# Two-deep expert pipeline for the tail sequences: borrowed PSUM banks and SBUF scratch, low-part split moved from Pool to DVE

A Trainium2 kernel in raw Bass, reviewed for correctness before it was run.

## The reference

~~~python
import numpy as np
import jax
import jax.numpy as jnp
def _softmax(x, axis=-1):
    return jax.nn.softmax(x, axis=axis)
def _gelu(x):
    return jax.nn.gelu(x, approximate=True)
def _silu(x):
    return jax.nn.silu(x)
def _sigmoid(x):
    return jax.nn.sigmoid(x)
def _layernorm(x, axis=-1, eps=1e-05):
    m = jnp.mean(x, axis=axis, keepdims=True)
    v = jnp.var(x, axis=axis, keepdims=True)
    return (x - m) / jnp.sqrt(v + eps)
def _scatter_add(tgt, idx, src, axis=0):
    return tgt.at[idx].add(src)
def _segment_sum(src, seg, n):
    return jax.ops.segment_sum(src, seg, n)
kernel_name = 'mk_seq_postln_d1_jaxref_r8_8a362b'
def setup_inputs(seed: int=0):
    np.random.seed(seed)
    _w = jnp.asarray
    def _L0_attn_setup():
        import jax, jax.numpy as jnp
        import numpy as np
        import math
        N_HEAD = 16
        K_SPARSE = 64
        key = jax.random.key(seed)
        ks = jax.random.split(key, 12)
        B, T, C = (1, 256, 128)
        s = 0.02
        return {'x': jax.random.normal(ks[0], (B, T, C), jnp.float32), 'Wq': jax.random.normal(ks[1], (C, C), jnp.float32) * s, 'bq': jax.random.normal(ks[2], (C,), jnp.float32) * s, 'Wk': jax.random.normal(ks[3], (C, C), jnp.float32) * s, 'bk': jax.random.normal(ks[4], (C,), jnp.float32) * s, 'Wv': jax.random.normal(ks[5], (C, C), jnp.float32) * s, 'bv': jax.random.normal(ks[6], (C,), jnp.float32) * s, 'Wo': jax.random.normal(ks[7], (C, C), jnp.float32) * s, 'bo': jax.random.normal(ks[8], (C,), jnp.float32) * s, 'Wks': jax.random.normal(ks[9], (C,), jnp.float32) * s, 'bks': jax.random.normal(ks[10], (), jnp.float32) * s}
    _L0_attn_in = _L0_attn_setup()
    def _L0_ffn_setup():
        import jax, jax.numpy as jnp
        import numpy as np
        DIM = 128
        HIDDEN = 128
        NUM_EXPERTS = 8
        TOP_K = 2
        key = jax.random.key(seed)
        ks = jax.random.split(key, 8)
        std = 0.02
        x = jax.random.normal(ks[0], (2, 128, DIM), dtype=jnp.float32)
        gate_w = jax.random.normal(ks[1], (NUM_EXPERTS, DIM), dtype=jnp.float32) * std
        w1 = jax.random.normal(ks[2], (NUM_EXPERTS, DIM, HIDDEN), dtype=jnp.float32) * std
        w2 = jax.random.normal(ks[3], (NUM_EXPERTS, HIDDEN, DIM), dtype=jnp.float32) * std
        w3 = jax.random.normal(ks[4], (NUM_EXPERTS, DIM, HIDDEN), dtype=jnp.float32) * std
        w1s = jax.random.normal(ks[5], (1, DIM, HIDDEN), dtype=jnp.float32) * std
        w2s = jax.random.normal(ks[6], (1, HIDDEN, DIM), dtype=jnp.float32) * std
        w3s = jax.random.normal(ks[7], (1, DIM, HIDDEN), dtype=jnp.float32) * std
        return {'x': x, 'gate_w': gate_w, 'w1': w1, 'w2': w2, 'w3': w3, 'w1s': w1s, 'w2s': w2s, 'w3s': w3s}
    _L0_ffn_in = _L0_ffn_setup()
    _d = {'L0_attn_x': _L0_attn_in['x'], 'L0_attn_Wq': _L0_attn_in['Wq'], 'L0_attn_bq': _L0_attn_in['bq'], 'L0_attn_Wk': _L0_attn_in['Wk'], 'L0_attn_bk': _L0_attn_in['bk'], 'L0_attn_Wv': _L0_attn_in['Wv'], 'L0_attn_bv': _L0_attn_in['bv'], 'L0_attn_Wo': _L0_attn_in['Wo'], 'L0_attn_bo': _L0_attn_in['bo'], 'L0_attn_Wks': _L0_attn_in['Wks'], 'L0_attn_bks': _L0_attn_in['bks'], 'L0_ffn_gate_w': _L0_ffn_in['gate_w'], 'L0_ffn_w1': _L0_ffn_in['w1'], 'L0_ffn_w2': _L0_ffn_in['w2'], 'L0_ffn_w3': _L0_ffn_in['w3'], 'L0_ffn_w1s': _L0_ffn_in['w1s'], 'L0_ffn_w2s': _L0_ffn_in['w2s'], 'L0_ffn_w3s': _L0_ffn_in['w3s']}
    _x0 = _d['L0_attn_x']
    _d['L0_attn_x'] = jax.random.normal(jax.random.fold_in(jax.random.key(seed), 1), (16, 512, 128), dtype=_x0.dtype)
    del _x0
    return _d
def reference(L0_attn_x, L0_attn_Wq, L0_attn_bq, L0_attn_Wk, L0_attn_bk, L0_attn_Wv, L0_attn_bv, L0_attn_Wo, L0_attn_bo, L0_attn_Wks, L0_attn_bks, L0_ffn_gate_w, L0_ffn_w1, L0_ffn_w2, L0_ffn_w3, L0_ffn_w1s, L0_ffn_w2s, L0_ffn_w3s):
    def _L0_attn_ref(x, Wq, bq, Wk, bk, Wv, bv, Wo, bo, Wks, bks):
        import jax, jax.numpy as jnp
        import numpy as np
        import math
        N_HEAD = 16
        K_SPARSE = 64
        B, T, C = x.shape
        nh = N_HEAD
        hs = C // nh
        k_val = min(K_SPARSE, T)
        q = (x @ Wq.T + bq).reshape(B, T, nh, hs).transpose(0, 2, 1, 3)
        k = (x @ Wk.T + bk).reshape(B, T, nh, hs).transpose(0, 2, 1, 3)
        v = (x @ Wv.T + bv).reshape(B, T, nh, hs).transpose(0, 2, 1, 3)
        key_scores = x @ Wks + bks
        pos = jnp.arange(T)
        causal = pos[None, :] <= pos[:, None]
        masked = jnp.where(causal[None], key_scores[:, None, :], -jnp.inf)
        _, top_k_idx = jax.lax.top_k(masked, k_val)
        top_k_idx = jnp.minimum(top_k_idx, pos[None, :, None])
        bi = jnp.arange(B)[:, None, None, None]
        hi = jnp.arange(nh)[None, :, None, None]
        gi = top_k_idx[:, None, :, :]
        sparse_k = k[bi, hi, gi]
        sparse_v = v[bi, hi, gi]
        scale = 1.0 / math.sqrt(hs)
        logits = jnp.einsum('bhtd,bhtkd->bhtk', q, sparse_k) * scale
        probs = jax.nn.softmax(logits, axis=-1)
        out = jnp.einsum('bhtk,bhtkd->bhtd', probs, sparse_v)
        out = out.transpose(0, 2, 1, 3).reshape(B, T, C)
        return out @ Wo.T + bo
    def _L0_ffn_ref(x, gate_w, w1, w2, w3, w1s, w2s, w3s):
        import jax, jax.numpy as jnp
        import numpy as np
        DIM = 128
        HIDDEN = 128
        NUM_EXPERTS = 8
        TOP_K = 2
        bs, slen, dim = x.shape
        xt = x.reshape(bs * slen, dim)
        logits = xt @ gate_w.T
        scores = jax.nn.softmax(logits.astype(jnp.float32), axis=1).astype(x.dtype)
        top_scores, sel = jax.lax.top_k(scores, TOP_K)
        sel_flat = sel.reshape(-1)
        order = jnp.argsort(sel_flat, stable=True)
        top_scores_sorted = top_scores.reshape(-1)[order]
        token_idx = order // TOP_K
        eid = sel_flat[order]
        routed_in = xt[token_idx] * top_scores_sorted[:, None]
        out_routed = jnp.zeros_like(routed_in)
        for e in range(NUM_EXPERTS):
            m = (eid == e)[:, None]
            xe = jnp.where(m, routed_in, 0.0)
            h = jax.nn.silu(xe @ w1[e]) * (xe @ w3[e])
            out_routed = out_routed + jnp.where(m, h @ w2[e], 0.0)
        hs = jax.nn.silu(xt @ w1s[0]) * (xt @ w3s[0])
        out = hs @ w2s[0]
        out = out.at[token_idx].add(out_routed)
        return out.reshape(bs, slen, dim)
    x = L0_attn_x
    x = _layernorm(x + _L0_attn_ref(x, L0_attn_Wq, L0_attn_bq, L0_attn_Wk, L0_attn_bk, L0_attn_Wv, L0_attn_bv, L0_attn_Wo, L0_attn_bo, L0_attn_Wks, L0_attn_bks), axis=-1)
    x = _layernorm(x + _L0_ffn_ref(x, L0_ffn_gate_w, L0_ffn_w1, L0_ffn_w2, L0_ffn_w3, L0_ffn_w1s, L0_ffn_w2s, L0_ffn_w3s), axis=-1)
    return x
_drawn_inputs = setup_inputs
def setup_inputs(seed=0):
    import zlib
    import numpy as np
    out = dict(_drawn_inputs(seed))
    spreads = {}
    factors = {'L0_attn_Wq': 8.0,
     'L0_attn_bq': 8.0,
     'L0_attn_Wk': 8.0,
     'L0_attn_bk': 8.0,
     'L0_attn_Wv': 4.318,
     'L0_attn_bv': 8.0,
     'L0_attn_Wo': 3.986,
     'L0_attn_bo': 2.682,
     'L0_attn_Wks': 7.166,
     'L0_ffn_gate_w': 8.0,
     'L0_ffn_w1': 8.0,
     'L0_ffn_w2': 8.0,
     'L0_ffn_w3': 8.0,
     'L0_ffn_w1s': 8.0,
     'L0_ffn_w2s': 8.0,
     'L0_ffn_w3s': 8.0}
    for name, (base, spread) in spreads.items():
        noise = np.random.default_rng([zlib.crc32(name.encode()), seed]).standard_normal(out[name].shape)
        drawn = base * np.exp(spread * noise) if base else spread * noise
        out[name] = jnp.asarray(drawn.astype(out[name].dtype))
    for name, factor in factors.items():
        out[name] = (out[name] * factor).astype(out[name].dtype)
    return out
~~~

## The kernel before

This version passed the check below.

Parts that the change does not touch are left out, as marked.

~~~python
from contextlib import ExitStack
import numpy as np
import concourse.bass as bass
from concourse import mybir
ALU = mybir.AluOpType
ACT = mybir.ActivationFunctionType
F32 = mybir.dt.float32
BF16 = mybir.dt.bfloat16
F32R = mybir.dt.float32r
AX_X = mybir.AxisListType.X
P = 128
B, T, C = 16, 512, 128
HEADS = 16
HS = C // HEADS
KEEP = 64
QB = 64
NBLK = T // QB
NCAND = NBLK - 1
EXPERTS = 8
NE = EXPERTS + 1
HIDDEN = 128
TILES = T // P
SCALE = 1.0 / HS ** 0.5
EPS = 1e-5
MASKED = -1e30
KVS = 2 * C + 1
PAIRS = HEADS // 2
GRP = 4
SHARED = EXPERTS
ORDER = [SHARED] + list(range(EXPERTS))
FIRST_PARTS = [("seen", P), ("future", P), ("future0", P)]
CONST_PARTS = [("ident", P), ("before", P),
# ... lines 33 to 52 left out
def post_ln_layer(nc, x, x_t, wq_t, bq, w_kvs, b_kvs, wo_t, bo, gate_t, w1, w3, w2, consts, first_consts, out):
    gate_dram = nc.dram_tensor("gate_dram", (2, EXPERTS, T), F32, kind="Internal").ap()
    with ExitStack() as ctx:
        def sb(name, shape, dt=F32):
            return ctx.enter_context(nc.sbuf_tensor(name, shape, dt))
        def bank(name):
            return ctx.enter_context(nc.psum_tensor(name, [P, 512], F32))
        def sem(name):
            return ctx.enter_context(nc.semaphore(name))
# ... lines 62 to 80 left out
        gate_w = sb("gate_w", [P, EXPERTS])
        w_hi = sb("w_hi", [P, 2, NE, HIDDEN], F32R)
        w_lo = sb("w_lo", [P, 2, NE, HIDDEN], F32R)
        w2_sb = sb("w2_sb", [P, NE, C])
        xt_sb = sb("xt_sb", [P, 2, T])
        xn_sb = sb("xn_sb", [P, 2, TILES, C])
        q_sb = sb("q_sb", [P, T])
        q_hi = sb("q_hi", [P, 2, T], F32R)
        q_lo = sb("q_lo", [P, 2, T], F32R)
        qbd_hi = sb("qbd_hi", [P, NBLK, HEADS, QB], F32R)
        qbd_lo = sb("qbd_lo", [P, NBLK, HEADS, QB], F32R)
        qbd_bf = sb("qbd_bf", [P, 2, HEADS, QB], BF16)
        kvs = sb("kvs", [P, NCAND, KVS])
        vals = sb("vals", [P, NCAND, 2, C])
        kt = sb("kt", [P, P])
        kt_hi = sb("kt_hi", [P, NCAND, P], F32R)
        kt_lo = sb("kt_lo", [P, NCAND, P], F32R)
        kt_bf = sb("kt_bf", [P, NCAND, P], BF16)
        ties = sb("ties", [P, P])
        beats = sb("beats", [P, P], BF16)
        wins = sb("wins", [P, 1])
        perm = sb("perm", [P, KEEP])
        mask = sb("mask", [P, NBLK, P], BF16)
        rowmax = sb("rowmax", [P, 2, PAIRS])
        maxmask = sb("maxmask", [P, 2, 4, P], BF16)
        probs = sb("probs", [P, 2, HEADS, QB])
        rden = sb("rden", [P, 2, QB])
        attn = sb("attn", [P, 2, 2, QB])
        z1 = sb("z1", [P, TILES, C])
        stats = sb("stats", [P, TILES, 6])
        mv = sb("mv", [P, TILES, 2])
        rstd = sb("rstd", [P, TILES])
        eps = sb("eps", [P, TILES])
        var = sb("var", [P, TILES])
        var2 = sb("var2", [P, TILES])
        minus_half = sb("minus_half", [P, TILES])
        x1 = sb("x1", [P, 2, TILES, C])
        x1t = sb("x1t", [P, 2, T])
        lmax = sb("lmax", [P, TILES])
        lsub = sb("lsub", [P, TILES, EXPERTS])
        lexp = sb("lexp", [P, TILES, EXPERTS])
        lsum = sb("lsum", [P, TILES])
        linv = sb("linv", [P, TILES])
        score = sb("score", [P, TILES, EXPERTS])
        better = sb("better", [P, TILES, EXPERTS, EXPERTS])
        equal = sb("equal", [P, TILES, EXPERTS, EXPERTS])
        rank8 = sb("rank8", [P, TILES, EXPERTS])
        gate = sb("gate", [P, TILES, EXPERTS])
        gate_rows = sb("gate_rows", [EXPERTS, T])
        gate_b = sb("gate_b", [P, EXPERTS, T])
        xe = sb("xe", [P, T])
        x_hi = sb("x_hi", [P, 2, T], F32R)
        x_lo = sb("x_lo", [P, 2, T], F32R)
        tanh_g = sb("tanh_g", [P, T])
        gated = tanh_g
        hid = sb("hid", [P, 2, T])
        z2 = sb("z2", [P, TILES, C])
        n_in, n_first = 2 * NE * HIDDEN, sum(w for _, w in FIRST_PARTS)
        gate_space = gate_b[:].rearrange("p e t -> p (e t)")
        w_in = gate_space[:, 0:n_in].rearrange("p (w e h) -> p w e h", w=2, e=NE)
        wo_in = gate_space[:, n_in:n_in + C]
        first_table = gate_space[:, n_in + C:n_in + C + n_first]
        for i, (n, w) in enumerate(FIRST_PARTS):
            tables[n] = first_table[:, i * P:i * P + w]
        stats2 = sb("stats2", [P, TILES, 6])
        mv2 = sb("mv2", [P, TILES, 2])
        rstd2 = sb("rstd2", [P, TILES])
        y_sb = sb("y_sb", [P, 2, TILES, C])
        bank_a = bank("bank_a")
        bank_b = bank("bank_b")
        bank_kv = bank("bank_kv")
        bank_o = bank("bank_o")
        bank_m = bank("bank_m")
        bank_g = bank("bank_g")
        bank_u = bank("bank_u")
        bank_f = bank("bank_f")
        first_in = sem("first_in")
# ... lines 158 to 230 left out
        y_last_ready = sem("y_last_ready")
        xe_ready = sem("xe_ready")
        x_lo_ready = sem("x_lo_ready")
        N_FIRST, N_WEIGHTS = 6, 7
        N_MASKED = 2 * NBLK
        PART = NBLK // 2
        QBD_DMAS = HEADS
        GATES_FIRST = 2
        def wait(eng, s, count):
            if not (isinstance(count, int) and count <= 0):
                eng.wait_ge(s, count)
        class Seq:
            def __init__(self, n, half, d=0):
                self.n, self.half = n + (half + d) // 2, (half + d) % 2
                self.b = 2 * self.n + self.half
        LOOP_FROM, LOOP_TO = 2, B - 2
        def steps(eng, step):
            def peeled(b):
                step(b // 2, b % 2, lambda d: 0 <= b + d < B)
            for b in range(LOOP_FROM):
                peeled(b)
            with eng.Fori(0, (LOOP_TO - LOOP_FROM) // 2) as i:
                for half in range(2):
                    step(i + LOOP_FROM // 2, half, lambda d: True)
            for b in range(LOOP_TO, B + 2):
                peeled(b)
        def spread_first(eng, k, src, dst, done):
            eng.tensor_tensor(dst[:, k], src[:, 0, QB * k:QB * (k + 1)].unsqueeze(1).to_broadcast([P, HEADS, QB]),
                              tables["head"].unsqueeze(2).to_broadcast([P, HEADS, QB]), ALU.mult).then_inc(done, 1)
        block = ctx.enter_context(nc.Block())
        @block.sync
        def _(sp):
            first = [(wq_sb[:], wq_t), (bq_sb[:], bq), (wkvs_sb[:], w_kvs),
                     (bias_all[:], b_kvs.to_broadcast([P, KVS])), (table[:], consts),
                     (first_table, first_consts)]
            loads = [(bias_new[KEEP:P, :], b_kvs.to_broadcast([P - KEEP, KVS])),
                     (wo_in, wo_t), (bo_sb[:], bo.to_broadcast([P, C])), (gate_w[:], gate_t),
                     (w_in[:, 0], w1), (w_in[:, 1], w3), (w2_sb[:], w2)]
            def load_xt(s):
                sp.dma_start(xt_sb[:, s.half, :], x_t[s.b]).then_inc(xt_in[s.half], 16)
            def load_xn(s):
                sp.dma_start(xn_sb[:, s.half, :, :],
                             x[s.b].rearrange("(t p) c -> p t c", p=P)).then_inc(xn_in[s.half], 16)
            def hold(s, count):
                wait(sp, s, count)
                sp.sem_inc(waited, 1)
            def spread_queries(s, part):
                blocks = slice(part * PART, (part + 1) * PART)
                for src, dst, arrived in ((q_hi, qbd_hi, qbd_hi_in), (q_lo, qbd_lo, qbd_lo_in)):
                    for h in range(HEADS):
                        rows = slice(h * HS, (h + 1) * HS)
                        sp.dma_start(dst[rows, blocks, h, :].bitcast(F32),
                                     src[rows, s.half, :].bitcast(F32).rearrange("p (k q) -> p k q", q=QB)[:, blocks, :]
                                     ).then_inc(arrived[part], 16)
            load_xt(Seq(0, 0))
            for dst, src in first:
                sp.dma_start(dst, src).then_inc(first_in, 16)
            for dst, src in loads:
                sp.dma_start(dst, src).then_inc(weights_in, 16)
            load_xn(Seq(0, 0))
            for half in range(2):
# ... lines 292 to 294 left out
            def step(n, half, has):
# ... lines 296 to 307 left out
                if has(-2):
# ... lines 309 to 312 left out
                    sp.dma_start(out[prev2.b].rearrange("(t p) c -> p t c", p=P),
                                 y_sb[:, prev2.half, :, :]).then_inc(y_out[prev2.half], 16)
            steps(sp, step)
            for half in range(2):
                sp.wait_ge(y_out[half], 16 * (B // 2) + 16)
        @block.gpsimd
        def _(pool):
            pool.memset(qbd_lo[:, PART:NBLK].bitcast(F32), 0.0).then_inc(zeroed, 1)
            pool.memset(minus_half[:], -0.5).then_inc(half_set, 1)
            pool.memset(eps[:], EPS).then_inc(half_set, 1)
            pool.wait_ge(half_set, 2)
            def split_q(s):
                pool.wait_ge(q_ready, s.b + 1)
                pool.tensor_tensor(q_lo[:, s.half, :], q_sb[:], q_hi[:, s.half, :],
                                   ALU.subtract).then_inc(q_lo_ready, 1)
            def split_keys(s, c):
                pool.wait_ge(kt_ready, NCAND * s.b + c)
                pool.tensor_tensor(kt_lo[:, c - 1, :], kt[:], kt_hi[:, c - 1, :],
                                   ALU.subtract).then_inc(kt_lo_ready, 1)
            split_q(Seq(0, 0))
            pool.wait_ge(q_lo_ready, 1)
            pool.wait_ge(first_in, 16 * N_FIRST)
            for k in range(PART):
                spread_first(pool, k, q_lo, qbd_lo, first_lo)
            split_keys(Seq(0, 0), 1)
            pool.wait_ge(weights_in, 16 * N_WEIGHTS)
            pool.wait_ge(w_hi_ready, 1)
            pool.tensor_tensor(w_lo[:], w_in, w_hi[:], ALU.subtract).then_inc(w_lo_ready, 1)
            pool.wait_ge(w_lo_ready, 1)
            def scale_x(s, n):
                if n == 1 + GATES_FIRST:
                    pool.wait_ge(gate_in[1], 16 * s.b + 16)
                if n == 1:
                    pool.wait_ge(gate_in[0], 16 * s.b + 16)
                    wait(pool, x_lo_ready, NE * s.b)
                else:
                    pool.wait_ge(x_lo_ready, NE * s.b + n)
                pool.tensor_tensor(xe[:], x1t[:, s.half, :], gate_b[:, ORDER[n], :], ALU.mult).then_inc(xe_ready, 1)
            def split_x(s, n):
                src = x1t[:, s.half, :] if n == 0 else xe[:]
                half_ = (s.half + n) % 2
                pool.wait_ge(x_hi_ready, NE * s.b + n + 1)
                pool.tensor_tensor(x_lo[:, half_, :], src, x_hi[:, half_, :], ALU.subtract).then_inc(x_lo_ready, 1)
            def weigh(s):
                pool.wait_ge(exp_done, N_MASKED * s.b + 2)
                e = probs[0:QB, 0, :, :]
                pool.tensor_tensor(e, e, tables["times"][0:QB, :].unsqueeze(1).to_broadcast([QB, HEADS, QB]),
                                   ALU.mult).then_inc(weighted, 1)
            def finish(s, by_dve):
                pool.wait_ge(mv2_ready, s.b + 1)
                pool.tensor_tensor(var2[:], mv2[:, :, 1], eps[:], ALU.add).then_inc(var2_done, 1)
                pool.wait_ge(var2_done, s.b + 1)
                pool.tensor_tensor(rstd2[:], var2[:], minus_half[:], ALU.pow).then_inc(rstd2_ready, 1)
                if by_dve:
                    return
                pool.tensor_tensor(z2[:], z2[:], mv2[:, :, 0:1].to_broadcast([P, TILES, C]),
                                   ALU.subtract).then_inc(centred, 1)
                pool.wait_ge(rstd2_ready, s.b + 1)
                pool.wait_ge(centred, s.b + 1)
                pool.wait_ge(y_out[s.half], 16 * s.n + 16)
                pool.tensor_tensor(y_sb[:, s.half], z2[:], rstd2[:].unsqueeze(2).to_broadcast([P, TILES, C]),
                                   ALU.mult).then_inc(y_ready, 1)
            def gates_to_dram(s):
                pool.wait_ge(gate_rows_ready, s.b + 1)
                pool.sem_inc(waited, 1)
                pool.dma_start(gate_dram[s.half], gate_rows[:]).then_inc(gate_out, 16)
            def gates_to_all(s):
                pool.wait_ge(gate_out, 16 * s.b + 16)
                wait(pool, xe_ready, EXPERTS * s.b)
                if isinstance(s.b, int) and s.b == 0:
                    pool.wait_ge(wo2_ready, 1)
                pool.sem_inc(waited, 1)
                for part, e in enumerate((slice(0, GATES_FIRST), slice(GATES_FIRST, EXPERTS))):
                    pool.dma_start(gate_b[:, e, :].rearrange("p e t -> p (e t)"),
                                   gate_dram[s.half, e].rearrange("e t -> (e t)").partition_broadcast(P)
# ... lines 388 to 426 left out
        def _(pe):
# ... lines 428 to 438 left out
            def project(s, c):
                wait(pe, mask_ready, NCAND * s.b + c - 1)
                if c == 1:
                    mm(bank_kv[:, 0:KVS], xt_sb[:, s.half, 0:P], wkvs_sb[:]).then_inc(kv_done, 1)
# ... lines 443 to 455 left out
            def logits_a(s, k, g):
                c = max(k, 1) - 1
                if g == 0:
                    pe.wait_ge(qbf_ready, NBLK * s.b + k + 1)
                if k == 0 and g == 0:
                    pe.wait_ge(kt_ready, NCAND * s.b + 1)
                if k > 0 and g == 0:
                    pe.wait_ge(mask_ready, NCAND * s.b + k)
                    pe.wait_ge(kt_ready, NCAND * s.b + k)
                wait(pe, max_ready, N_MASKED * s.b + 2 * k + g)
                mm(bank_a[:], ident_bf[:], mask[:, k, :].unsqueeze(1).to_broadcast([P, 4, P]), stop=False)
                for p in range(4):
# ... lines 468 to 471 left out
            def logits_b(s, k, g):
                c = max(k, 1) - 1
                wait(pe, exp_done, N_MASKED * s.b + 2 * k + g)
                if isinstance(s.b, int) and s.b == 0 and k < PART:
                    pe.wait_ge(first_lo, k + 1)
# ... lines 477 to 482 left out
                mm(bank_b[:], kt_lo[:, c, :], hi, start=False, stop=False)
                pe.wait_ge(maxmask_ready[g], NBLK * s.b + k + 1)
                for p in range(4):
                    last = mm(bank_b[:, p * P:(p + 1) * P], maxmask[:, g, p, :], negid_bf[:],
                              start=False, stop=p == 3)
                last.then_inc(b_done, 1)
            def values(s, k):
                c = max(k, 1) - 1
                wait(pe, attn_ready, NBLK * s.b + k)
                pe.wait_ge(vals_ready, NCAND * s.b + c + 1)
                pe.wait_ge(exp_done, N_MASKED * s.b + 2 * k + 2)
                if k == 0:
                    pe.wait_ge(weighted, s.b + 1)
                for col in range(2):
                    for pair in range(2):
                        for g in range(GRP):
# ... lines 499 to 501 left out
                            last = mm(bank_o[rows, P * col:P * (col + 1)], lhs,
                                      probs[:, k % 2, h:h + 2, :].rearrange("p h q -> p (h q)"),
                                      start=col == 0 and pair == 0, stop=pair == 1)
                last.then_inc(o_done, 1)
            def project_out(s, j):
                pe.wait_ge(attn_ready, NBLK * s.b + 2 * j + 2)
                if isinstance(s.b, int) and s.b == 0:
                    pe.wait_ge(wo2_ready, 1)
                use_bank_m(z1_ready, TILES * s.b + j + 1)
# ... lines 511 to 519 left out
                last.then_inc(x1t_done, 1)
            def gate_logits(s):
                pe.wait_ge(x1t_ready, s.b + 1)
                use_bank_m(lsub_ready, s.b + 1)
                for t in range(TILES):
                    last = mm(bank_m[:, EXPERTS * t:EXPERTS * (t + 1)], x1t[:, s.half, t * P:(t + 1) * P], gate_w[:])
                last.then_inc(logit_done, 1)
            def turn_gates(s):
                pe.wait_ge(gate_ready, s.b + 1)
                use_bank_m(gate_rows_ready, s.b + 1)
                for t in range(TILES):
                    last = pe.transpose(bank_m[0:EXPERTS, t * P:(t + 1) * P], gate[:, t, :], ident)
                last.then_inc(gatet_done, 1)
            def up(s, n):
                e = ORDER[n]
                wait(pe, hid_ready, NE * s.b + n)
                pe.wait_ge(x_lo_ready, NE * s.b + n + 1)
                if isinstance(s.b, int) and s.b == 0 and n == 0:
                    pe.wait_ge(w_lo_ready, 1)
                hi, lo = x_hi[:, (s.half + n) % 2, :], x_lo[:, (s.half + n) % 2, :]
                for w, (bank_, done) in enumerate(((bank_g, g_done), (bank_u, u_done))):
                    mm(bank_[:], w_hi[:, w, e, :], hi, stop=False)
                    mm(bank_[:], w_hi[:, w, e, :], lo, start=False, stop=False)
                    mm(bank_[:], w_lo[:, w, e, :], hi, start=False).then_inc(done, 1)
            def down(s, n):
                e = ORDER[n]
                pe.wait_ge(hid_ready, NE * s.b + n + 1)
                if n == 0:
                    wait(pe, z2_ready, s.b)
                for t in range(TILES):
                    last = mm(bank_f[:, t * C:(t + 1) * C], hid[:, (s.half + n) % 2, t * P:(t + 1) * P], w2_sb[:, e, :],
                              start=n == 0 and t == 0, stop=n == NE - 1)
                if n == NE - 1:
                    last.then_inc(ffn_done, 1)
            pe.wait_ge(first_in, 16 * N_FIRST)
            queries(Seq(0, 0))
# ... lines 556 to 558 left out
            def step(n, half, has):
                now, nxt, prev, prev2 = Seq(n, half), Seq(n, half, 1), Seq(n, half, -1), Seq(n, half, -2)
                if has(0):
                    m_reader[0] = (kt_ready, NCAND * now.b + 1)
                for k in range(NBLK):
                    if has(0):
                        logits_a(now, k, 0)
                    if k == 4 and has(-1) and not has(0):
                        gate_logits(prev)
                    if k < 7 and has(-2):
                        up(prev2, k + 2)
                    if k == 7 and has(-1):
                        up(prev, 1)
# ... lines 572 to 617 left out
        def _(act):
            act.wait_ge(first_in, 16 * N_FIRST)
            def queries(s):
                act.wait_ge(q_done, s.b + 1)
                wait(act, q_lo_ready, s.b)
                act.activation(q_sb[:], bank_m[:], ACT.Identity, bias=bq_sb[:])
                act.activation(q_hi[:, s.half, :], bank_m[:], ACT.Identity, bias=bq_sb[:]).then_inc(q_ready, 1)
            def round_queries(s, k):
                if isinstance(s.b, int) and s.b == 0 and k < PART:
                    act.wait_ge(first_hi, k + 1)
                elif k % PART == 0:
                    act.wait_ge(qbd_hi_in[k // PART], QBD_DMAS * 16 * (s.b + k // PART))
                wait(act, a_done, N_MASKED * s.b + 2 * k - 2)
                act.activation(qbd_bf[:, k % 2].rearrange("p h q -> p (h q)"),
                               qbd_hi[:, k].rearrange("p h q -> p (h q)"), ACT.Copy).then_inc(qbf_ready, 1)
            def pair_values(s, c):
                act.wait_ge(kvs_ready, NCAND * s.b + c)
                for pair in range(2):
                    last = act.activation(
                        vals[:, c - 1, pair].rearrange("p (g r i) -> p g r i", g=GRP, r=2)[:, :, pair, :],
                        kvs[:, c - 1, C:2 * C].rearrange("p (g r i) -> p g r i", g=GRP, r=2)[:, :, pair, :], ACT.Copy)
                last.then_inc(vals_ready, 1)
            def keys(s, c):
                act.wait_ge(tp_done, NCAND * s.b + c)
                wait(act, kt_lo_ready, NCAND * s.b + c - 1)
                act.activation(kt_bf[:, c - 1, :], bank_m[:, 0:P], ACT.Copy)
                act.activation(kt_hi[:, c - 1, :], bank_m[:, 0:P], ACT.Copy)
                act.activation(kt[:], bank_m[:, 0:P], ACT.Copy).then_inc(kt_ready, 1)
            def exp_gates(s):
                act.wait_ge(lsub_ready, s.b + 1)
                act.activation(lexp[:], lsub[:], ACT.Exp).then_inc(lexp_ready, 1)
            def exps(s, k, g):
                act.wait_ge(b_done, N_MASKED * s.b + 2 * k + g + 1)
                act.activation(probs[:, k % 2, 8 * g:8 * g + 8, :].rearrange("p h q -> p (h q)"),
                               bank_b[:], ACT.Exp, scale=SCALE).then_inc(exp_done, 1)
            def max_less_mask(s, k):
                act.wait_ge(max_ready, N_MASKED * s.b + 2 * k + 2)
                for p in range(4):
                    last = act.activation(maxmask[:, 1, p, :], mask[:, k, :], ACT.Identity,
                                          bias=rowmax[:, k % 2, 4 + p:5 + p], scale=-1.0)
                last.then_inc(maxmask_ready[1], 1)
            def tanh(s, n):
                act.wait_ge(g_done, NE * s.b + n + 1)
                act.activation(tanh_g[:], bank_g[:], ACT.Tanh, scale=0.5).then_inc(tanh_done, 1)
            def upper_x(s, n):
                wait(act, u_done, NE * s.b + n - 1)
                if n > 0:
                    act.wait_ge(xe_ready, EXPERTS * s.b + n)
                else:
                    act.wait_ge(x1t_ready, s.b + 1)
                src = x1t[:, s.half, :] if n == 0 else xe[:]
                act.activation(x_hi[:, (s.half + n) % 2, :], src, ACT.Copy).then_inc(x_hi_ready, 1)
            queries(Seq(0, 0))
            round_queries(Seq(0, 0), 0)
            pair_values(Seq(0, 0), 1)
            keys(Seq(0, 0), 1)
            act.wait_ge(weights_in, 16 * N_WEIGHTS)
            act.activation(w_hi[:], w_in, ACT.Copy).then_inc(w_hi_ready, 1)
            def step(n, half, has):
                now, nxt, prev, prev2 = Seq(n, half), Seq(n, half, 1), Seq(n, half, -1), Seq(n, half, -2)
                for k in range(NBLK):
                    if k == 4 and has(-1) and not has(0):
                        exp_gates(prev)
                    if k < 7 and has(-2):
                        tanh(prev2, k + 2)
                    if k == 7 and has(-1):
                        tanh(prev, 1)
                    if k > 0 and has(0):
                        max_less_mask(now, k - 1)
                    if k == 0 and has(-1):
                        max_less_mask(prev, NBLK - 1)
                    if k < 6 and has(-2):
                        upper_x(prev2, k + 3)
                    if k == 7 and has(-1):
                        upper_x(prev, 2)
                    for g in range(2):
                        if g == 1 and k == 6 and has(-1):
                            tanh(prev, 0)
                            upper_x(prev, 1)
                        if g == 1 and k < NBLK - 1 and k not in (3, 4) and has(0):
                            round_queries(now, k + 1)
                        if g == 1 and k == NBLK - 1 and has(1):
                            pair_values(nxt, 1)
                            keys(nxt, 1)
                            round_queries(nxt, 0)
                        if has(0) and k > 0:
                            exps(now, k - 1, g)
                        if has(-1) and k == 0:
                            exps(prev, NBLK - 1, g)
                        if g == 0 and k in (3, 4) and has(0):
                            round_queries(now, k + 1)
                        if g == 0 and k == 3 and has(-1):
                            act.wait_ge(x1t_done, prev.b + 1)
                            act.activation(x1t[:, prev.half, :], bank_m[:], ACT.Copy).then_inc(x1t_ready, 1)
                        if g == 0 and k == 4 and has(-1) and has(0):
                            exp_gates(prev)
                        if g == 0 and k == 4 and has(1):
                            queries(nxt)
                        if g == 0 and k == (5 if has(0) else 4) and has(-1):
                            act.wait_ge(gatet_done, prev.b + 1)
                            act.activation(gate_rows[:], bank_m[0:EXPERTS, :], ACT.Copy).then_inc(gate_rows_ready, 1)
                        if g == 1 and k == 5 and has(-1):
                            upper_x(prev, 0)
                    if has(0) and k + 2 <= NCAND:
                        pair_values(now, k + 2)
# ... lines 723 to 725 left out
        def _(dve):
            dve.memset(qbd_hi[:, PART:NBLK].bitcast(F32), 0.0).then_inc(zeroed, 1)
            dve.memset(vals[:], 0.0)
            dve.memset(ones_pair[:], 0.0).then_inc(ones_zeroed, 1)
# ... lines 730 to 744 left out
            def ranks(s, c):
                dve.wait_ge(tp_done, NCAND * s.b + c)
                own = kvs[:, c - 1, 2 * C:KVS]
                dve.scalar_tensor_tensor(ties[:], bank_kv[:, 3 * P:4 * P], own, tables["before"],
                                         ALU.is_equal, ALU.mult).then_inc(ties_done, 1)
                dve.wait_ge(ties_done, NCAND * s.b + c)
                dve.scalar_tensor_tensor(beats[:], bank_kv[:, 3 * P:4 * P], own, ties[:],
# ... lines 752 to 755 left out
            def masks(s, c):
                dve.wait_ge(count_done, NCAND * s.b + c)
                dve.tensor_scalar(mask[:, c, :], bank_kv[:, 3 * P:4 * P], KEEP - 0.5, MASKED,
                                  ALU.is_ge, ALU.mult).then_inc(mask_ready, 1)
            def maxima(s, k, g):
                dve.wait_ge(a_done, N_MASKED * s.b + 2 * k + g + 1)
                dve.tensor_reduce(rowmax[:, k % 2, 4 * g:4 * g + 4],
                                  bank_a[:].rearrange("p (a j) -> p a j", a=4), AX_X, ALU.max).then_inc(max_ready, 1)
            def max_less_mask(s, k):
                dve.wait_ge(max_ready, N_MASKED * s.b + 2 * k + 1)
                wait(dve, b_done, N_MASKED * s.b + 2 * k - 1)
                dve.sem_inc(waited, 1)
                for p in range(4):
# ... lines 769 to 771 left out
            def normalise(s, k):
                dve.wait_ge(o_done, NBLK * s.b + k + 1)
                dve.reciprocal(rden[:].rearrange("p h q -> p (h q)"), bank_o[:, P:2 * P]).then_inc(rden_done, 1)
                dve.wait_ge(rden_done, NBLK * s.b + k + 1)
                dve.tensor_tensor(attn[:, :, k % 2, :], bank_o[:, 0:P].rearrange("p (h q) -> p h q", h=2),
                                  rden[:], ALU.mult).then_inc(attn_ready, 1)
            def residual(s, j):
                dve.wait_ge(y_done, TILES * s.b + j + 1)
# ... lines 780 to 807 left out
            def gates_shift(s):
# ... lines 809 to 812 left out
                dve.tensor_tensor(lsub[:], logits, lmax[:].unsqueeze(2).to_broadcast(over_e),
                                  ALU.subtract).then_inc(lsub_ready, 1)
            def gate_chain(s, ins, at):
                ins.then_inc(gate_step, 1)
                dve.wait_ge(gate_step, 9 * s.b + at)
            def pairs_of(s):
                return (score[:].unsqueeze(2).to_broadcast(over_ee), score[:].unsqueeze(3).to_broadcast(over_ee))
            def gates_softmax(s):
                dve.wait_ge(lexp_ready, s.b + 1)
                gate_chain(s, dve.tensor_reduce(lsum[:], lexp[:], AX_X, ALU.add), 2)
                gate_chain(s, dve.reciprocal(linv[:], lsum[:]), 3)
                gate_chain(s, dve.tensor_tensor(score[:], lexp[:], linv[:].unsqueeze(2).to_broadcast(over_e),
                                                ALU.mult), 4)
                other, own = pairs_of(s)
                gate_chain(s, dve.tensor_tensor(equal[:], other, own, ALU.is_equal), 5)
                ee = equal[:].rearrange("p t e f -> p t (e f)")
                gate_chain(s, dve.tensor_tensor(ee, ee, tables["lower8"].unsqueeze(1).to_broadcast(
                    [P, TILES, EXPERTS ** 2]), ALU.mult), 6)
            def gates_choose(s):
                other, own = pairs_of(s)
                gate_chain(s, dve.tensor_tensor(better[:], other, own, ALU.is_gt), 7)
                gate_chain(s, dve.tensor_tensor(better[:], better[:], equal[:], ALU.add), 8)
                gate_chain(s, dve.tensor_reduce(rank8[:], better[:], AX_X, ALU.add), 9)
                dve.scalar_tensor_tensor(gate[:], rank8[:], 1.5, score[:], ALU.is_lt, ALU.mult).then_inc(gate_ready, 1)
            def hidden(s, n):
                dve.wait_ge(tanh_done, NE * s.b + n + 1)
                dve.scalar_tensor_tensor(gated[:], tanh_g[:], 1.0, bank_g[:],
                                         ALU.add, ALU.mult).then_inc(gated_done, 1)
                dve.wait_ge(u_done, NE * s.b + n + 1)
                dve.wait_ge(gated_done, NE * s.b + n + 1)
                dve.scalar_tensor_tensor(hid[:, (s.half + n) % 2, :], gated[:], 0.5, bank_u[:],
                                         ALU.mult, ALU.mult).then_inc(hid_ready, 1)
            dve.wait_ge(q_ready, 1)
            spread_first(dve, 0, q_hi, qbd_hi, first_hi)
            candidates(Seq(0, 0), 1)
            for k in range(1, PART):
                spread_first(dve, k, q_hi, qbd_hi, first_hi)
            dve.wait_ge(weights_in, 16 * N_WEIGHTS)
            for h in range(2):
                last = dve.tensor_scalar(wo2[:, h, :], wo_in, tables["odd"][:, h:h + 1], None, ALU.mult)
            last.then_inc(wo2_ready, 1)
            def step(n, half, has):
                now, nxt, prev, prev2 = Seq(n, half), Seq(n, half, 1), Seq(n, half, -1), Seq(n, half, -2)
                for k in range(NBLK):
                    if has(0):
                        maxima(now, k, 0)
# ... lines 859 to 862 left out
                    if k == 7 and has(-2):
                        dve.wait_ge(ffn_done, prev2.b + 1)
                        dve.tensor_tensor(z2[:], bank_f[:].rearrange("p (t c) -> p t c", c=C), x1[:, prev2.half],
                                          ALU.add).then_inc(z2_ready, 1)
                    if k in (4, 6) and has(0):
                        residual(now, k // 2 - 2)
                    if k in (0, 2) and has(-1):
                        residual(prev, k // 2 + 2)
                    if has(0):
                        maxima(now, k, 1)
                    if k == 4 and has(-1):
                        gates_shift(prev)
                    if k == 4 and has(-1) and not has(0):
                        gates_softmax(prev)
                        gates_choose(prev)
                    if k == 5 and has(-1) and has(0):
                        gates_choose(prev)
                    if k < 7 and has(-2):
                        hidden(prev2, k + 2)
                    if k == 7 and has(-1):
                        hidden(prev, 1)
                    if k == 2 and has(-1):
                        layernorm_stats(prev, z1, z1_ready, TILES * prev.b + TILES, stats, stats_done, mv, mv_ready)
                    if k == 3 and has(-1):
                        layernorm_apply(prev)
                    if k == 4 and has(-1) and has(0):
                        gates_softmax(prev)
                    if k == 0 and not has(-1) and has(-2) and not has(0):
                        finish_last(Seq(n, half, -3))
                    if k == 7 and has(-2):
                        layernorm_stats(prev2, z2, z2_ready, prev2.b + 1, stats2, stats2_done, mv2, mv2_ready)
                    if k == 7 and has(-2) and not has(-1):
                        finish_last(prev2)
                    if has(0) and k < NCAND:
                        masks(now, k + 1)
# ... lines 898 to 905 left out
                    if k < 2 and has(-1):
                        normalise(prev, NBLK - 2 + k)
            steps(dve, step)
def kernel(**inputs):
# ... lines 910 to 930 left out
    args = [nc.dram_tensor(n, v.shape, mybir.dt.from_np(v.dtype), kind="ExternalInput").ap() for n, v in arrays.items()]
    args.append(nc.dram_tensor("out_y", (B, T, C), F32, kind="ExternalOutput").ap())
# ... lines 933 to 936 left out
~~~

## The change

Once the last sequence's attention has finished, its logit banks, `q_sb` and `probs` are idle. The change uses them as a second set of buffers for the last thirteen expert units (sequence 14 from expert step 5, and all of sequence 15), alternating on the parity of `NE * s.b + n`. The waits for those units are relaxed by one, so that a unit's matmuls, tanh and gating can overlap the unit before it. The `x - x_hi` split for those units moves from Pool to DVE, and ACT issues `upper_x(prev2, k + 3)` ahead of `tanh(prev2, k + 2)`, the earlier unit's tanh.

~~~diff
--- before.py
+++ after.py
@@ -103,8 +103,9 @@
         mask = sb("mask", [P, NBLK, P], BF16)
         rowmax = sb("rowmax", [P, 2, PAIRS])
         maxmask = sb("maxmask", [P, 2, 4, P], BF16)
         probs = sb("probs", [P, 2, HEADS, QB])
+        probs_space = probs[:].rearrange("p k h q -> p (k h q)")[:, 0:T]
         rden = sb("rden", [P, 2, QB])
         attn = sb("attn", [P, 2, 2, QB])
         z1 = sb("z1", [P, TILES, C])
         stats = sb("stats", [P, TILES, 6])
@@ -131,9 +132,8 @@
         xe = sb("xe", [P, T])
         x_hi = sb("x_hi", [P, 2, T], F32R)
         x_lo = sb("x_lo", [P, 2, T], F32R)
         tanh_g = sb("tanh_g", [P, T])
-        gated = tanh_g
         hid = sb("hid", [P, 2, T])
         z2 = sb("z2", [P, TILES, C])
         n_in, n_first = 2 * NE * HIDDEN, sum(w for _, w in FIRST_PARTS)
         gate_space = gate_b[:].rearrange("p e t -> p (e t)")
@@ -256,8 +256,21 @@
                 peeled(b)
         def spread_first(eng, k, src, dst, done):
             eng.tensor_tensor(dst[:, k], src[:, 0, QB * k:QB * (k + 1)].unsqueeze(1).to_broadcast([P, HEADS, QB]),
                               tables["head"].unsqueeze(2).to_broadcast([P, HEADS, QB]), ALU.mult).then_inc(done, 1)
+        LAST_FROM = 5
+        def is_last(s, n):
+            return isinstance(s.b, int) and (s.b == B - 1 or s.b == B - 2 and n >= LAST_FROM)
+        def is_odd(s, n):
+            return is_last(s, n) and (NE * s.b + n) % 2 == 1
+        def banks_of(s, n):
+            return (bank_a, bank_b) if is_odd(s, n) else (bank_g, bank_u)
+        def tanh_of(s, n):
+            return q_sb[:] if is_odd(s, n) else tanh_g[:]
+        def x_of(s, n):
+            if n == 0:
+                return x1t[:, s.half, :]
+            return probs_space if is_odd(s, n) else xe[:]
         block = ctx.enter_context(nc.Block())
         @block.sync
         def _(sp):
             first = [(wq_sb[:], wq_t), (bq_sb[:], bq), (wkvs_sb[:], w_kvs),
@@ -343,14 +356,18 @@
                 if n == 1 + GATES_FIRST:
                     pool.wait_ge(gate_in[1], 16 * s.b + 16)
                 if n == 1:
                     pool.wait_ge(gate_in[0], 16 * s.b + 16)
-                    wait(pool, x_lo_ready, NE * s.b)
+                if is_last(s, n):
+                    pool.wait_ge(x_lo_ready, NE * s.b + n - 1)
+                    pool.wait_ge(o_done, NBLK * B)
                 else:
-                    pool.wait_ge(x_lo_ready, NE * s.b + n)
-                pool.tensor_tensor(xe[:], x1t[:, s.half, :], gate_b[:, ORDER[n], :], ALU.mult).then_inc(xe_ready, 1)
+                    wait(pool, x_lo_ready, NE * s.b + (0 if n == 1 else n))
+                pool.tensor_tensor(x_of(s, n), x1t[:, s.half, :], gate_b[:, ORDER[n], :], ALU.mult).then_inc(xe_ready, 1)
             def split_x(s, n):
-                src = x1t[:, s.half, :] if n == 0 else xe[:]
+                if is_last(s, n):
+                    return
+                src = x_of(s, n)
                 half_ = (s.half + n) % 2
                 pool.wait_ge(x_hi_ready, NE * s.b + n + 1)
                 pool.tensor_tensor(x_lo[:, half_, :], src, x_hi[:, half_, :], ALU.subtract).then_inc(x_lo_ready, 1)
             def weigh(s):
@@ -531,14 +548,19 @@
                     last = pe.transpose(bank_m[0:EXPERTS, t * P:(t + 1) * P], gate[:, t, :], ident)
                 last.then_inc(gatet_done, 1)
             def up(s, n):
                 e = ORDER[n]
-                wait(pe, hid_ready, NE * s.b + n)
+                if is_last(s, n):
+                    pe.wait_ge(hid_ready, NE * s.b + n - 1)
+                    pe.wait_ge(max_ready, N_MASKED * B)
+                    pe.wait_ge(exp_done, N_MASKED * B)
+                else:
+                    wait(pe, hid_ready, NE * s.b + n)
                 pe.wait_ge(x_lo_ready, NE * s.b + n + 1)
                 if isinstance(s.b, int) and s.b == 0 and n == 0:
                     pe.wait_ge(w_lo_ready, 1)
                 hi, lo = x_hi[:, (s.half + n) % 2, :], x_lo[:, (s.half + n) % 2, :]
-                for w, (bank_, done) in enumerate(((bank_g, g_done), (bank_u, u_done))):
+                for w, (bank_, done) in enumerate(zip(banks_of(s, n), (g_done, u_done))):
                     mm(bank_[:], w_hi[:, w, e, :], hi, stop=False)
                     mm(bank_[:], w_hi[:, w, e, :], lo, start=False, stop=False)
                     mm(bank_[:], w_lo[:, w, e, :], hi, start=False).then_inc(done, 1)
             def down(s, n):
@@ -657,17 +679,16 @@
                                           bias=rowmax[:, k % 2, 4 + p:5 + p], scale=-1.0)
                 last.then_inc(maxmask_ready[1], 1)
             def tanh(s, n):
                 act.wait_ge(g_done, NE * s.b + n + 1)
-                act.activation(tanh_g[:], bank_g[:], ACT.Tanh, scale=0.5).then_inc(tanh_done, 1)
+                act.activation(tanh_of(s, n), banks_of(s, n)[0][:], ACT.Tanh, scale=0.5).then_inc(tanh_done, 1)
             def upper_x(s, n):
                 wait(act, u_done, NE * s.b + n - 1)
                 if n > 0:
                     act.wait_ge(xe_ready, EXPERTS * s.b + n)
                 else:
                     act.wait_ge(x1t_ready, s.b + 1)
-                src = x1t[:, s.half, :] if n == 0 else xe[:]
-                act.activation(x_hi[:, (s.half + n) % 2, :], src, ACT.Copy).then_inc(x_hi_ready, 1)
+                act.activation(x_hi[:, (s.half + n) % 2, :], x_of(s, n), ACT.Copy).then_inc(x_hi_ready, 1)
             queries(Seq(0, 0))
             round_queries(Seq(0, 0), 0)
             pair_values(Seq(0, 0), 1)
             keys(Seq(0, 0), 1)
@@ -677,17 +698,19 @@
                 now, nxt, prev, prev2 = Seq(n, half), Seq(n, half, 1), Seq(n, half, -1), Seq(n, half, -2)
                 for k in range(NBLK):
                     if k == 4 and has(-1) and not has(0):
                         exp_gates(prev)
+                    if k < 6 and has(-2) and is_last(prev2, k + 3):
+                        upper_x(prev2, k + 3)
                     if k < 7 and has(-2):
                         tanh(prev2, k + 2)
                     if k == 7 and has(-1):
                         tanh(prev, 1)
                     if k > 0 and has(0):
                         max_less_mask(now, k - 1)
                     if k == 0 and has(-1):
                         max_less_mask(prev, NBLK - 1)
-                    if k < 6 and has(-2):
+                    if k < 6 and has(-2) and not is_last(prev2, k + 3):
                         upper_x(prev2, k + 3)
                     if k == 7 and has(-1):
                         upper_x(prev, 2)
                     for g in range(2):
@@ -833,15 +856,24 @@
                 gate_chain(s, dve.tensor_tensor(better[:], other, own, ALU.is_gt), 7)
                 gate_chain(s, dve.tensor_tensor(better[:], better[:], equal[:], ALU.add), 8)
                 gate_chain(s, dve.tensor_reduce(rank8[:], better[:], AX_X, ALU.add), 9)
                 dve.scalar_tensor_tensor(gate[:], rank8[:], 1.5, score[:], ALU.is_lt, ALU.mult).then_inc(gate_ready, 1)
+            def lower_x(s, n):
+                if not is_last(s, n):
+                    return
+                half_ = (s.half + n) % 2
+                dve.wait_ge(x_hi_ready, NE * s.b + n + 1)
+                dve.tensor_tensor(x_lo[:, half_, :], x_of(s, n), x_hi[:, half_, :],
+                                  ALU.subtract).then_inc(x_lo_ready, 1)
             def hidden(s, n):
                 dve.wait_ge(tanh_done, NE * s.b + n + 1)
-                dve.scalar_tensor_tensor(gated[:], tanh_g[:], 1.0, bank_g[:],
+                gated = tanh_of(s, n)
+                bank_of_g, bank_of_u = banks_of(s, n)
+                dve.scalar_tensor_tensor(gated, gated, 1.0, bank_of_g[:],
                                          ALU.add, ALU.mult).then_inc(gated_done, 1)
                 dve.wait_ge(u_done, NE * s.b + n + 1)
                 dve.wait_ge(gated_done, NE * s.b + n + 1)
-                dve.scalar_tensor_tensor(hid[:, (s.half + n) % 2, :], gated[:], 0.5, bank_u[:],
+                dve.scalar_tensor_tensor(hid[:, (s.half + n) % 2, :], gated, 0.5, bank_of_u[:],
                                          ALU.mult, ALU.mult).then_inc(hid_ready, 1)
             dve.wait_ge(q_ready, 1)
             spread_first(dve, 0, q_hi, qbd_hi, first_hi)
             candidates(Seq(0, 0), 1)
@@ -876,10 +908,14 @@
                         gates_softmax(prev)
                         gates_choose(prev)
                     if k == 5 and has(-1) and has(0):
                         gates_choose(prev)
+                    if k < 6 and has(-2):
+                        lower_x(prev2, k + 3)
                     if k < 7 and has(-2):
                         hidden(prev2, k + 2)
+                    if k >= 5 and has(-1):
+                        lower_x(prev, k - 5)
                     if k == 7 and has(-1):
                         hidden(prev, 1)
                     if k == 2 and has(-1):
                         layernorm_stats(prev, z1, z1_ready, TILES * prev.b + TILES, stats, stats_done, mv, mv_ready)
~~~

## The check

The check is the build for the chip, then a run in the instruction-level simulator with its race detector on. The run must end, and the outputs must be finite and agree with the reference within bounds. The ways it can end:

A. it passes
B. a data race: two accesses to the same memory (SBUF, PSUM or DRAM) that nothing orders, a PSUM bank conflict among them
C. a semaphore race: a wait that different increments can meet, or an increment or clear that is not ordered with a wait and can change what the wait sees
D. deadlock or hang: instructions wait on each other for ever, whether the build finds the cycle, the simulator stops, or the run times out
E. NaN or inf turns up in an output or on the way
F. wrong values: finite, but they differ from the reference by more than the check allows
G. a read of memory that was never written or still holds another tile's data, or an access out of bounds
H. the build refuses the kernel: no space, an operand or instruction that the hardware rules do not allow, or a check of the builder such as low-precision accumulation
I. the chip stops the program with an error

## The review, before the run

Number the units G = 9b + n. `is_last` holds for G = 131..143, and odd G takes the borrowed buffers. Inside `Fori`, `s.b` is not an int, so the old path stays. These units run only in peeled steps 16 and 17.

**Borrowed banks.** `bank_a` was last read by `maxima`, and `bank_b` by `exps`. `up` waits `max_ready` and `exp_done` at `N_MASKED * B` = 256, exactly 16 increments × 16 sequences. Later reuse: `up(G)` waits `hid_ready >= G-1`, so hidden(G-2), the last reader of the same-parity banks, is done. At the switch, G=131 enters free banks, and G=132 waits 131, so hidden(130) has left `bank_g` and `bank_u`. Safe.

**`tanh_g` / `q_sb`.** tanh(G) follows up(G), hence hidden(G-2). The last old reader of `q_sb` is `split_q(15)` on Pool. Pool then issues scale_x(131), whose `xe_ready` ACT takes before tanh(131). Ordered.

**`xe` / `probs_space`.** The view is the first 512 columns of `probs`. Pool waits `o_done` at 128 = 8 × 16, so every `values` matmul has finished. scale_x(G) waits `x_lo_ready >= G-1`, so x_lo(G-2) has read the same-parity buffer, and its ACT reader finished earlier. For (15,1), G=136, the count is 135, which covers G=134, the last user of `xe`.

**`x_hi`, `x_lo`, `hid`.** `upper_x` still waits `u_done >= G-1`. lower_x(G) waits `x_hi_ready >= G+1`, so up(G-2) has finished with that `x_lo` half. `hid` relies on PE order between `down` and `up`, which is unchanged.

**`x_lo_ready` now has two producers.** Pool makes increments 1..131 and DVE makes 132..144. A wait would be ambiguous if DVE's first increment could pass Pool's last. split_x(130) precedes scale_x(131) in Pool order, because the old wait required it. scale_x(131) raises `xe_ready` to 117, then ACT raises `x_hi_ready` to 132, then DVE increments. The order holds through Pool's in-order completion. The passing version already relied on in-order completion on ACT: the `q_sb` write has no increment of its own and is covered by the next instruction's `q_ready`.

**Deadlock, step 16.**
- k=2: lower_x(131) needs upper_x(131), now ahead of tanh(130). It needs u_done 130 and scale_x(131), which needs x_lo 130 and `values(15,7)`. That last depends on exps at k=0 and normalise(15,6), both earlier in their queues.
- k=4: upper_x(133) and tanh(132) come before the `gatet_done` wait. The gate work on DVE precedes lower_x(133).
- k=5: lower_x(134) and lower_x(135) each need only earlier ACT work; hidden(133) also needs `u_done` from up(133).
- k=6: lower_x(136) needs `xe_ready` 121, hence the gates of sequence 15 and x_lo 135, both earlier.
- k=7: up(136) needs x_lo 137, already issued at k=6. lower_x(137) needs scale_x(137).

Step 17 gives n = 3..8 for `lower_x`, so DVE makes 13 increments in G order without gap or repeat.

**Least trusted place.** Pool's step order is not shown. If `finish(14)` stood ahead of scale_x(15,2), Pool would wait for `mv2_ready`, while DVE at k=7 sits in lower_x(15,2) before `layernorm_stats`: a cycle. Any Pool first-layernorm work placed before scale_x(14,5) would be similar. Both placements would also have delayed the old pipeline, and DVE's `finish_last(Seq(n, half, -3))` suggests that finishing comes later.

**Dtypes and numerics.** DVE already writes F32R in `spread_first`. The subtraction is the same as on Pool, with both SBUF inputs at partition 0. Each `scalar_tensor_tensor` still takes one PSUM input, within the limit in the Trainium skill's "PSUM — Partial Sum Buffer". Matmuls into the borrowed banks start a fresh group over all 512 columns, so no old sum survives. No new memory is allocated, and the borrowed views are written before they are read.

Chances: A 0.76, B 0.06, C 0.05, D 0.08, E 0.01, F 0.02, G 0.01, H 0.01, I 0.00.
Forecast: A.

## The result

The version passed the check.

## Which parts matter

Each of these was run through the same check:

- the change without its part at lines 535 to 540 (from `wait(pe, hid_ready, NE * s.b + n)`) of the kernel before: produced NaN or inf ("NonfiniteError: stats2 has 142 nonfinite elements, 18.489583333333336%")
- the change without its part at lines 661 to 669 (from `act.activation(tanh_g[:], bank_g[:], ACT.Tanh, scale=0.5).then_inc(tan`) of the kernel before: failed with a data race ("PsumBankConflict: PSUM bank conflict (core 0): Activation READ(bank_g) and the earlier DVE READ(bank_g) both use PSUM bank 5, partitions 0-31, and nothing orders them: the earlier instruction is DVE instruction #2411 and engine Activation is only synchronized with DVE instructions through #2410. Two engines may not access one 2048-byte PSUM bank within the same 32-partition quadrant at the same time, reads included and whether or not their bytes overlap (here partitions 0-127 on DVE and 0-127 on Activation): the bank is one single-ported RAM per partitio")

## Why

The change holds because each doubled buffer keeps a reuse distance of at least two units for G = 9b + n from 131 to 143. Every engine that touches a borrowed buffer picks its copy through `is_odd`.

**Bank choice.** `up` writes `banks_of(s, n)`, and `tanh` and `hidden` read the same pair. The relaxed wait `pe.wait_ge(hid_ready, NE * s.b + n - 1)` proves only that `hidden` of G-2 is done, so unit G must not touch the banks of unit G-1. Two runs with a part left out bear on this.

- Without the part in `tanh` and `upper_x`, ACT's `tanh` always reads `bank_g` and writes `tanh_g`, and `upper_x` reads `xe` for every n above 0. The run ended in a `PsumBankConflict` between an ACT read and a DVE read of `bank_g`, with ACT synchronised only through the DVE instruction just before. That fits the DVE order shown: `lower_x(prev2, k + 3)` stands directly before `hidden(prev2, k + 2)`. The chain `x_lo_ready`, `up`, `g_done` carries the first to ACT, but nothing shown carries the second. Which unit was hit was not counted out.
- Without the part in `up`, the old full wait is back and the matmuls always go to `bank_g` and `bank_u`, while odd units are still read from `bank_a` and `bank_b`. The run gave nonfinite values in `stats2`. A likely path: the leftovers carry `MASKED = -1e30`. `bank_a` holds query by key and `bank_b` key by query, so an unmasked value can multiply a masked one. The square of about 1e30 in the statistics overflows fp32. The intermediate values were not printed.

**Parity.** `(NE * s.b + n) % 2` uses the global number. NE is 9, so parity by `n` alone would give G = 134 (n = 8) and G = 135 (n = 0) the same banks. `up(135)` waits only for 134 `hid_ready` increments, that is, through hidden(133). Nothing shown would then keep the two units from overlapping in `bank_g` (not run).

**Handover of the borrowed memory.** `max_ready` and `exp_done` must reach 256, which is 16 per sequence over 16 sequences, so `maxima` and `exps` have left `bank_a` and `bank_b`. `o_done` must reach 128 before Pool writes `probs_space`, so every `values` matmul has finished. No run isolates these waits: the left-out part in `up` took the first two away together with the bank choice.

**Input scaling.** `scale_x(G)` waits `x_lo_ready` at G-1, so every split through G-2 has read its copy. ACT read each of those copies earlier, because the split waits for `x_hi_ready`. For G = 136 the count is 135, which covers G = 134, the last user of `xe`.

**Two producers of `x_lo_ready`.** Pool makes increments 1 to 131 and DVE makes 132 to 144. They do not cross as long as Pool completes in order: scale_x(131) follows split_x(130) on Pool, then `xe_ready`, `upper_x` and `x_hi_ready` lead to the first `lower_x`. The check reported no semaphore race.

**Order on ACT.** For the last units, `upper_x(prev2, k + 3)` stands before `tanh(prev2, k + 2)`. On DVE, `lower_x` of a unit stands before `hidden` of the unit before it. `upper_x(G)` waits for `u_done` at G-1, so the x halves stay free of readers. The effect of keeping the old ACT order was not run.

The evidence does not settle whether each relaxed wait is needed by itself, nor how much time the change saves. The Pool and PE step orders are partly left out; for those, the full run's pass is the evidence.

## On a chip

The pass says nothing of the time gained: by the Trainium skill's "SBUF — State Buffer", a DVE instruction with two SBUF inputs, such as the new `lower_x`, contends with Pool instructions that read SBUF, and one blocks until the other ends. Whether the chip's F32R rounding, activation results and matmul sums stay within the bounds rests on nothing shown.

## The review in hindsight

The forecast of A was right. The deciding step was to number the units globally and derive from `hid_ready >= G-1` that the same-parity banks are free: "so hidden(G-2), the last reader of the same-parity banks, is done". The run without the `tanh` part shows the other side of this: once ACT reads `bank_g` for every unit, the ordering against DVE is gone and the simulator reports a bank conflict.

The count of the two producers of `x_lo_ready`, 131 from Pool and 13 from DVE, together with the chain from split_x(130) through scale_x(131) to the first `lower_x`, answered the semaphore question. The trace of DVE and ACT queues in step 16, which does not list k=3, covered much of the visible part of the deadlock question.

The place named as least trusted, Pool's step order, was a fair choice because its code is left out. The full run met no cycle there. The review did not say what would happen if the engines chose different banks, nor that parity by `n` alone would give the units on either side of a sequence boundary the same banks because NE is odd. Neither gap affected the forecast.

## What to carry to other kernels

When a wait is relaxed by one to run two units at once, check that every writer and every reader of the shared buffers picks its copy by the same rule. In the runs above, one engine left on the old choice gave a PSUM bank conflict in one case and nonfinite values, likely from leftover bank contents, in the other. Two reads of one PSUM bank within the same 32-partition quadrant by different engines also need an order, as the tool message states, so a reader that only looks at a bank must be counted too.
